# A change to a kernel

A Trainium2 kernel in raw Bass. Each change is traced through the code before it is run; then its result is given, and at the end why.

## The inputs

From the reference program:

~~~python
kernel_name = 'mk_adj_ffn_d1_adj_r2_e9e28b'
~~~

The reference program's inputs, by name, type and shape:

~~~text
x: float32 [4096, 128]
adj: int32 [4096, 4096]
L0_gnn_weight: float32 [256, 128]
L0_gnn_bias: float32 [128]
L0_ffn_Wr: float32 [128, 8]
L0_ffn_br: float32 [8]
L0_ffn_W1: float32 [8, 128, 256]
L0_ffn_b1: float32 [8, 256]
L0_ffn_W2: float32 [8, 256, 128]
L0_ffn_b2: float32 [8, 128]
L0_ffn_gamma: float32 [128]
L0_ffn_beta: float32 [128]
~~~

## The kernel

This version passes the check below.

~~~python
import math
from contextlib import ExitStack
import concourse.bass as bass
from concourse import mybir
from concourse.alu_op_type import AluOpType as ALU
F32 = mybir.dt.float32
F32R = mybir.dt.float32r
F16 = mybir.dt.float16
I32 = mybir.dt.int32
U32 = mybir.dt.uint32
ACT = mybir.ActivationFunctionType
AX = mybir.AxisListType
def gnn_moe_kernel(nc, x, adj, gnn_weight, gnn_bias, Wr, br, W1, b1, W2, b2, gamma, beta, out):
    P = 128
    Q, L = 4, 32
    N, D = x.shape
    E, _, F = W1.shape
    T = N // P
    QS = N // Q
    NB = T // 2
    BR = QS // NB
    SPLIT = 4096.0
    EPS = 1e-5
    CAPACITY = float(math.ceil(N * 1.25 / E))
    TOPK = 2
    NC = F // P
    HC = TOPK * NC
    TC = 4
    NF = T // TC
    FW = TC * P
    LAST = NB - 1
    PEEL = 5
    with ExitStack() as ctx:
        def sb(name, shape, dt=F32):
            return ctx.enter_context(nc.sbuf_tensor(name, shape, dt))
        def sem(name):
            return ctx.enter_context(nc.semaphore(name))
        adj_raw = [sb(f"adj_raw{s}", [P, Q, 2, QS], I32) for s in range(2)]
        adj_pair = sb("adj_pair", [P, Q, QS, 2], F16)
        adj_t = [sb(f"adj_t{s}", [P, Q, L, 2 * L], F16) for s in range(2)]
        deg_part = [sb(f"deg_part{s}", [P, Q, 2]) for s in range(2)]
        deg_spread = [sb(f"deg_spread{s}", [P, 2, Q, L // 2, 2]) for s in range(2)]
        xs_parts = sb("xs_parts", [P, T, 2, D], F16)
        x_res = sb("x_res", [P, T, D])
        xs = sb("xs", [P, T, D])
        xn_hi = sb("xn_hi", [P, T * P], F32R)
        xn_lo = sb("xn_lo", [P, T * P], F32R)
        w1_hi = sb("w1_hi", [P, TOPK * F], F32R)
        w1_lo = sb("w1_lo", [P, TOPK * F], F32R)
        b1_rows = sb("b1_rows", [E * NC, P])
        b1_all = sb("b1_all", [P, E * NC])
        wg = sb("wg", [P, 2, D])
        bg_row = sb("bg_row", [1, D])
        wr = sb("wr", [P, E])
        br_all = sb("br_all", [P, E])
        gamma_all = sb("gamma_all", [P, D])
        beta_all = sb("beta_all", [P, D])
        ident = sb("ident", [P, P])
        ident16 = sb("ident16", [P, P], F16)
        lane_mask = sb("lane_mask", [P, L])
        split_const = sb("split_const", [P, P])
        neg_half = sb("neg_half", [P, 8])
        eps_const = sb("eps_const", [P, 2])
        ones_col = sb("ones_col", [P, 1])
        bn6 = sb("bn6", [P, T, 6])
        mv1 = sb("mv1", [P, T, 2])
        rstd1 = sb("rstd1", [P, T])
        bn6b = sb("bn6b", [P, 2, 6])
        x2_stage = [sb(f"x2_stage{s}", [P, 2, D]) for s in range(2)]
        xn_stage = [sb(f"xn_stage{s}", [P, 2, D]) for s in range(2)]
        mv2 = [sb(f"mv2_{s}", [P, 2, 2]) for s in range(2)]
        var2 = sb("var2", [P, 2])
        rstd2 = [sb(f"rstd2_{s}", [P, 2]) for s in range(2)]
        rdeg = [sb(f"rdeg{s}", [P, 2]) for s in range(2)]
        agg_sb = sb("agg_sb", [P, 2 * P])
        xs_t = sb("xs_t", [P, 2 * P])
        route = sb("route", [P, 24, E])
        top_idx = sb("top_idx", [P, 8], U32)
        b1_sel = sb("b1_sel", [P, TOPK, NC])
        b2_sel = sb("b2_sel", [P, D])
        free2 = adj_pair[:, :, :, :].rearrange("p k s e -> p (k s e)").bitcast(F32)
        w2_sel = free2[:, 0:HC * D].rearrange("p (k d) -> p k d", k=HC)
        free = adj_raw[0][:, :, :, :].rearrange("p k e s -> p (k e s)").bitcast(F32)
        free3 = adj_t[0][:, :, :, :].rearrange("p k b r -> p (k b r)").bitcast(F32)
        hid = [[free3[:, (s * HC + k) * FW:(s * HC + k + 1) * FW] for k in range(HC)] for s in range(2)]
        w1_all = free[:, 0:E * F]
        w2_all = free[:, E * F:E * F + E * NC * D].rearrange("p (k d) -> p k d", k=E * NC)
        b2_all = free[:, E * F + E * NC * D:E * F + E * NC * D + E * D]
        free1 = adj_raw[1][:, :, :, :].rearrange("p k e s -> p (k e s)").bitcast(F32)
        def slots(n, tiles):
            return [free1[:, n * FW + s * tiles * D:n * FW + (s + 1) * tiles * D].rearrange("p (t d) -> p t d", t=tiles)
                    for s in range(2)]
        skip, ysum, centred, result = slots(0, TC), slots(2, 2), slots(3, 2), slots(4, 2)
        bn6c = [sb(f"bn6c{h}", [P, 2, 6]) for h in range(2)]
        mv3 = [sb(f"mv3_{h}", [P, 2, 2]) for h in range(2)]
        var3 = [sb(f"var3_{h}", [P, 2]) for h in range(2)]
        rstd3 = [sb(f"rstd3_{h}", [P, 2]) for h in range(2)]
        bank = [ctx.enter_context(nc.psum_tensor(f"bank{i}", [P, 512], F32)) for i in range(8)]
        p_agg = [bank[0], bank[1]]
        p_xst, p_nb, p_self, p_deg = bank[2], bank[4], bank[5], bank[5][:, 2 * P:2 * P + 2]
        p_xnt = [bank[3][:, 0:2 * P], bank[6][:, 0:2 * P]]
        p_col, p_logit, p_b1 = bank[7][:, 0:1], bank[7][:, 8:8 + E], bank[7][:, P:P + E * NC]
        p_y = [[bank[4 + 2 * s + h][:, 0:2 * P] for h in range(2)] for s in range(2)]
        x_in = sem("x_in")
        weights_in = sem("weights_in")
        eps_set = sem("eps_set")
        ones_set = sem("ones_set")
        late_in = sem("late_in")
        xn2_kept = sem("xn2_kept")
        adj_in = [[sem(f"adj_in{s}_{k}") for k in range(Q)] for s in range(2)]
        consts_done = sem("consts_done")
        pool_step = sem("pool_step")
        bn1_done = sem("bn1_done")
        stats1_done = sem("stats1_done")
        rstd1_done = sem("rstd1_done")
        norm1_done = sem("norm1_done")
        high_done = sem("high_done")
        low_done = sem("low_done")
        cast_done = sem("cast_done")
        turned = sem("turned")
        spread_done = sem("spread_done")
        agg_done = sem("agg_done")
        xst_done = sem("xst_done")
        agg_copied = sem("agg_copied")
        self_done = sem("self_done")
        nb_done = sem("nb_done")
        xst_copied = sem("xst_copied")
        self_added = sem("self_added")
        x2_done = sem("x2_done")
        bn2_done = sem("bn2_done")
        stats2_done = sem("stats2_done")
        var2_done = sem("var2_done")
        rstd2_done = sem("rstd2_done")
        norm2_done = sem("norm2_done")
        xnt_done = sem("xnt_done")
        xnt_copied = sem("xnt_copied")
        xn_lo_done = sem("xn_lo_done")
        w1_ready = sem("w1_ready")
        b1_ready = sem("b1_ready")
        beta_added = sem("beta_added")
        chain = sem("chain")
        col_summed = sem("col_summed")
        wr_scaled = sem("wr_scaled")
        b1_turned = sem("b1_turned")
        logits_done = sem("logits_done")
        exp_asked = sem("exp_asked")
        exp_done = sem("exp_done")
        sel_done = sem("sel_done")
        hid_mm_done = sem("hid_mm_done")
        gelu_done = sem("gelu_done")
        y_mm_done = sem("y_mm_done")
        skip_done = sem("skip_done")
        ysum_done = sem("ysum_done")
        bn3_done = sem("bn3_done")
        stats3_done = sem("stats3_done")
        var3_done = sem("var3_done")
        rstd3_done = sem("rstd3_done")
        centred_done = sem("centred_done")
        result_done = sem("result_done")
        stored = [sem(f"stored{h}") for h in range(2)]
        x_q = x.rearrange("(q b a) f -> q a b f", q=Q, b=T, a=L)
        out_t = out.rearrange("(q b a) f -> b q a f", q=Q, b=T, a=L)
        adj_v = adj.rearrange("(k n c e) (q s) -> n k e q c s", k=Q, n=NB, c=L, e=2, q=Q)
        block = ctx.enter_context(nc.Block())
        def x2_of(b, s):
            return x_res[:, 2 * b:2 * b + 2, :] if isinstance(b, int) and b >= LAST - 1 else x2_stage[s][:, :, :]
        def xn2_of(b, s):
            return xs[:, 2 * b:2 * b + 2, :] if isinstance(b, int) and b >= LAST - 3 else xn_stage[s][:, :, :]
        def live(b):
            return not isinstance(b, int) or 0 <= b < NB
        @block.sync
        def _(sp):
            for q in range(2):
                sp.dma_start(x_res[32 * q:32 * q + 32, :, :], x_q[q]).then_inc(x_in, 16)
            def load_adj(b, s, k):
                if not isinstance(b, int) or b >= 2:
                    sp.wait_ge(cast_done, 8 * b - 14 + 2 * k)
                for e in range(2):
                    sp.dma_start(adj_raw[s][:, k, e, :], adj_v[b, k, e]).then_inc(adj_in[s][k], 16)
            for b in range(2):
                for k in range(Q):
                    load_adj(b, b, k)
            with sp.Fori(2, NB - 1, 2) as b0:
                for s in range(2):
                    for k in range(Q):
                        load_adj(b0 + s, s, k)
            sp.wait_ge(cast_done, 8 * LAST)
            sp.dma_start(w1_all.rearrange("d (e f) -> d e f", e=E), W1.rearrange("e d f -> d e f"))\
              .then_inc(late_in, 16)
            sp.dma_start(w2_all, W2.rearrange("e (c f) d -> f (e c) d", c=NC)).then_inc(late_in, 16)
            sp.dma_start(b2_all, b2.rearrange("e d -> (e d)").partition_broadcast(P)).then_inc(late_in, 16)
            for p in range(2 * NF):
                h = p % 2
                sp.wait_ge(result_done, 2 * p + 2)
                for t in range(2):
                    sp.dma_start(out_t[2 * p + t], result[h][:, t, :]).then_inc(stored[h], 16)
            for h in range(2):
                sp.wait_ge(stored[h], 16 * 2 * NF)
        @block.scalar
        def _(act):
            for q in range(2, Q):
                act.dma_start(x_res[32 * q:32 * q + 32, :, :], x_q[q]).then_inc(x_in, 16)
            for g in range(4):
                act.wait_ge(norm1_done, 8 * (g + 1))
                act.activation(xs_parts[:, 8 * g:8 * g + 8, 0, :], xs[:, 8 * g:8 * g + 8, :], ACT.Copy)\
                   .then_inc(high_done, 1)
            def cast(s, k, e):
                act.activation(adj_pair[:, k, :, e], adj_raw[s][:, k, e, :], ACT.Copy,
                               accum_out=deg_part[s][:, k, e:e + 1]).then_inc(cast_done, 1)
            def keep_high(b, s):
                act.wait_ge(xnt_done, b + 1)
                act.activation(xn_hi[:, bass.ds(b * 2 * P, 2 * P)], p_xnt[s], ACT.Copy)\
                   .then_inc(xnt_copied, 1)
            def copies(g, s):
                if live(g):
                    act.wait_ge(xst_done, g + 1)
                    if not isinstance(g, int) or g >= 1:
                        act.wait_ge(self_done, g)
                    act.activation(xs_t[:, :], p_xst[:, 0:2 * P], ACT.Copy).then_inc(xst_copied, 1)
                if live(g - 1):
                    b = g - 1
                    act.wait_ge(agg_done, b + 1)
                    if not isinstance(b, int) or b >= 1:
                        act.wait_ge(nb_done, b)
                    act.activation(agg_sb[:, :].rearrange("p (h k a) -> p k h a", h=2, k=Q),
                                   p_agg[1 - s][:, 0:2 * P]
                                   .rearrange("p (k h a) -> p k h a", k=Q, h=2), ACT.Copy).then_inc(agg_copied, 1)
            def step(g, s):
                if live(g):
                    if not isinstance(g, int) or g >= 2:
                        act.wait_ge(spread_done, 2 * g - 2)
                    for k in range(Q):
                        act.wait_ge(adj_in[s][k], 16 * (g - s) + 32)
                        if not isinstance(g, int) or g >= 1:
                            act.wait_ge(turned, 4 * g - 3 + k)
                        cast(s, k, 0)
                        cast(s, k, 1)
                        if isinstance(g, int) and g == LAST and k == 2:
                            copies(g, s)
                if not isinstance(g, int) or g != LAST:
                    copies(g, s)
                if live(g - 4):
                    keep_high(g - 4, s)
            for g in range(PEEL):
                step(g, g % 2)
            with act.Fori(PEEL, NB - 2, 2) as g0:
                for j in range(2):
                    step(g0 + j, (PEEL + j) % 2)
            step(LAST, LAST % 2)
            keep_high(NB - 4, NB % 2)
            copies(NB, NB % 2)
            for b in range(NB - 3, NB):
                keep_high(b, b % 2)
            act.wait_ge(exp_asked, 1)
            act.activation(route[:, 2, :], route[:, 0, :], ACT.Exp, bias=route[:, 1, 0:1],
                           accum_out=route[:, 3, 0:1]).then_inc(exp_done, 1)
            act.wait_ge(exp_asked, 2)
            act.activation(route[:, 10, :], route[:, 8, :], ACT.Exp, bias=route[:, 9, 0:1],
                           accum_out=route[:, 11, 0:1]).then_inc(exp_done, 1)
            act.wait_ge(exp_asked, 3)
            act.activation(route[:, 15, 0:TOPK], route[:, 13, 0:TOPK], ACT.Exp, bias=route[:, 14, 0:1],
                           accum_out=route[:, 16, 0:1]).then_inc(exp_done, 1)
            act.activation(route[:, 22, 0:1], neg_half[:, 0:1], ACT.Gelu)
            act.wait_ge(b1_ready, 2)
            def gelus(f, s):
                for k in range(HC):
                    act.wait_ge(hid_mm_done, HC * f + k + 1)
                    if k == 0 and (not isinstance(f, int) or f >= 2):
                        act.wait_ge(y_mm_done, TC * f - TC)
                    act.activation(hid[s][k], bank[k][:, :], ACT.Gelu, bias=b1_sel[:, k // NC, k % NC:k % NC + 1])\
                       .then_inc(gelu_done, 1)
            gelus(0, 0)
            gelus(1, 1)
            with act.Fori(2, NF - 1, 2) as f0:
                gelus(f0, 0)
                gelus(f0 + 1, 1)
        @block.gpsimd
        def _(pool):
            for dst, src in (
                    (wg[:, :, :], gnn_weight.rearrange("(h f) o -> f h o", h=2)),
                    (bg_row[0:1, :], gnn_bias.unsqueeze(0)),
                    (wr[:, :], Wr),
                    (br_all[:, :], br.partition_broadcast(P)),
                    (gamma_all[:, :], gamma.partition_broadcast(P)),
                    (beta_all[:, :], beta.partition_broadcast(P)),
                    (b1_rows[:, :], b1.rearrange("e (c f) -> (e c) f", c=NC))):
                pool.dma_start(dst, src).then_inc(weights_in, 16)
            pool.memset(ident[:, :], 0.0).then_inc(pool_step, 1)
            pool.memset(neg_half[:, :], -0.5).then_inc(pool_step, 1)
            pool.memset(eps_const[:, :], EPS).then_inc(eps_set, 1)
            pool.memset(ones_col[:, :], 1.0).then_inc(ones_set, 1)
            pool.memset(split_const[:, :], SPLIT).then_inc(consts_done, 1)
            pool.wait_ge(pool_step, 2)
            pool.affine_select(out=ident[:, :], in_=ident[:, :], compare_op=ALU.not_equal, fill=1.0, base=0,
                               pattern=[[-1, P]], channel_multiplier=1).then_inc(consts_done, 1)
            pool.wait_ge(consts_done, 2)
            pool.tensor_copy(ident16[:, :], ident[:, :]).then_inc(consts_done, 1)
            pool.tensor_tensor(lane_mask[:, :], ident[:, 0:L], ident[:, L:2 * L], ALU.add).then_inc(pool_step, 1)
            for q in range(2, Q):
                pool.wait_ge(pool_step, q + 1)
                pool.tensor_tensor(lane_mask[:, :], lane_mask[:, :], ident[:, q * L:q * L + L], ALU.add)\
                    .then_inc(pool_step, 1)
            pool.wait_ge(pool_step, 5)
            for g in range(4):
                r = rstd1[:, 8 * g:8 * g + 8]
                pool.wait_ge(stats1_done, 8 * (g + 1))
                pool.tensor_scalar(r, mv1[:, 8 * g:8 * g + 8, 1], EPS, None, ALU.add).then_inc(pool_step, 1)
                pool.wait_ge(pool_step, 5 + 3 * g + 1)
                pool.tensor_tensor(r, r, neg_half[:, 0:8], ALU.pow).then_inc(pool_step, 1)
                pool.wait_ge(pool_step, 5 + 3 * g + 2)
                pool.tensor_scalar(r, r, SPLIT, None, ALU.mult).then_inc(pool_step, 1)
                pool.wait_ge(pool_step, 5 + 3 * g + 3)
                pool.engine_nop().then_inc(rstd1_done, 1)
            def step(g, s):
                if live(g - 3):
                    b = g - 3
                    pool.wait_ge(stats2_done, 2 * b + 2)
                    pool.tensor_tensor(var2[:, :], mv2[1 - s][:, :, 1], eps_const[:, 0:2], ALU.add).then_inc(var2_done, 1)
                    pool.wait_ge(var2_done, b + 1)
                    pool.tensor_tensor(rstd2[1 - s][:, :], var2[:, :], neg_half[:, 0:2], ALU.pow)\
                        .then_inc(rstd2_done, 1)
                if live(g):
                    pool.wait_ge(cast_done, 8 * g + 8)
                    if not isinstance(g, int) or g >= 2:
                        pool.wait_ge(self_done, g - 1)
                    for h in range(2):
                        pool.tensor_tensor(
                            deg_spread[s][:, h, :, :, :],
                            lane_mask[:, 16 * h:16 * h + 16].unsqueeze(1).unsqueeze(3).broadcast_to([P, Q, 16, 2]),
                            deg_part[s][:, :, :].unsqueeze(2).broadcast_to([P, Q, 16, 2]), ALU.mult)\
                            .then_inc(spread_done, 1)
                if live(g - 3):
                    pool.wait_ge(norm2_done, 2 * b + 2)
                    pool.tensor_tensor(x_res[:, bass.ds(2 * b, 2), :], x2_of(b, 1 - s),
                                       beta_all[:, :].unsqueeze(1).broadcast_to([P, 2, D]), ALU.add)\
                        .then_inc(beta_added, 1)
                    if not isinstance(b, int) or b < LAST - 3:
                        pool.tensor_copy(xs[:, bass.ds(2 * b, 2), :], xn_stage[1 - s][:, :, :]).then_inc(xn2_kept, 1)
            pool.wait_ge(weights_in, 16 * 7)
            pool.wait_ge(eps_set, 1)
            pool.wait_ge(low_done, 4)
            for g in range(PEEL):
                step(g, g % 2)
            with pool.Fori(PEEL, NB - 2, 2) as g0:
                for j in range(2):
                    step(g0 + j, (PEEL + j) % 2)
            step(NB - 1, 1)
            for g in range(NB, NB + 3):
                step(g, g % 2)
            def skips(f, s):
                pool.tensor_tensor(skip[s], xs[:, bass.ds(TC * f, TC), :],
                                   b2_sel[:, :].unsqueeze(1).broadcast_to([P, TC, D]), ALU.add)\
                    .then_inc(skip_done, 1)
            def rstds(p, h):
                pool.wait_ge(stats3_done, 2 * p + 2)
                pool.tensor_tensor(var3[h][:, :], mv3[h][:, :, 1], eps_const[:, :], ALU.add).then_inc(var3_done, 1)
                pool.wait_ge(var3_done, p + 1)
                pool.tensor_tensor(rstd3[h][:, :], var3[h][:, :], neg_half[:, 0:2], ALU.pow)\
                    .then_inc(rstd3_done, 1)
            pool.wait_ge(sel_done, 1)
            pool.wait_ge(xn2_kept, LAST - 3)
            pool.wait_ge(norm2_done, 2 * NB)
            skips(0, 0)
            skips(1, 1)
            with pool.Fori(0, NF - 3, 2) as f0:
                for s in range(2):
                    for h in range(2):
                        rstds((f0 + s) * 2 + h, h)
                    pool.wait_ge(ysum_done, (f0 + s) * 2 + 2)
                    skips(f0 + s + 2, s)
            for p in range(2 * NF - 4, 2 * NF):
                rstds(p, p % 2)
        @block.vector
        def _(dve):
            dve.wait_ge(x_in, 16 * Q)
            for b0 in range(0, T, 4):
                for b in range(b0, b0 + 4):
                    dve.bn_stats(bn6[:, b, :], x_res[:, b, :]).then_inc(bn1_done, 1)
                for b in range(b0, b0 + 4):
                    dve.wait_ge(bn1_done, b + 1)
                    dve.bn_aggr(mv1[:, b, :], bn6[:, b, :]).then_inc(stats1_done, 1)
            for g in range(4):
                dve.wait_ge(rstd1_done, g + 1)
                for b in range(8 * g, 8 * g + 8):
                    dve.tensor_scalar(xs[:, b, :], x_res[:, b, :], mv1[:, b, 0:1], rstd1[:, b:b + 1],
                                      ALU.subtract, ALU.mult).then_inc(norm1_done, 1)
            for g in range(4):
                dve.wait_ge(high_done, g + 1)
                dve.wait_ge(norm1_done, 8 * (g + 1))
                dve.tensor_tensor(xs_parts[:, 8 * g:8 * g + 8, 1, :], xs[:, 8 * g:8 * g + 8, :],
                                  xs_parts[:, 8 * g:8 * g + 8, 0, :], ALU.subtract).then_inc(low_done, 1)
            def turn(g, s, k):
                dve.wait_ge(cast_done, 8 * g + 2 * k + 2)
                dve.transpose(adj_t[s][:, k, :, :].rearrange("p b r -> p (b r)").bitcast(U32),
                              adj_pair[:, k, :, :].rearrange("p s e -> p (s e)").bitcast(U32)).then_inc(turned, 1)
            def self_term(b, s):
                dve.wait_ge(self_done, b + 1)
                if not isinstance(b, int) or 2 <= b < LAST - 1:
                    dve.wait_ge(beta_added, b - 1)
                dve.scalar_tensor_tensor(x2_of(b, s), p_self[:, 0:2 * P].rearrange("p (h d) -> p h d", h=2),
                                         1.0 / SPLIT, x_res[:, bass.ds(2 * b, 2), :], ALU.mult, ALU.add)\
                   .then_inc(self_added, 1)
                dve.reciprocal(rdeg[s][:, :], p_deg[:, 0:2]).then_inc(self_added, 1)
            def residual_and_stats(b, s):
                dve.wait_ge(nb_done, b + 1)
                dve.wait_ge(self_added, 2 * b + 2)
                for h in range(2):
                    xh = x2_of(b, s)[:, h, :]
                    dve.scalar_tensor_tensor(xh, p_nb[:, h * P:h * P + P], rdeg[s][:, h:h + 1], xh,
                                             ALU.mult, ALU.add).then_inc(x2_done, 1)
                dve.wait_ge(x2_done, 2 * b + 2)
                for h in range(2):
                    dve.bn_stats(bn6b[:, h, :], x2_of(b, s)[:, h, :]).then_inc(bn2_done, 1)
            def aggregate_stats(s):
                for h in range(2):
                    dve.bn_aggr(mv2[s][:, h, :], bn6b[:, h, :]).then_inc(stats2_done, 1)
            def normalise(b, s):
                dve.wait_ge(rstd2_done, b + 1)
                dve.wait_ge(stats2_done, 2 * b + 2)
                if not isinstance(b, int) or 2 <= b < LAST - 3:
                    dve.wait_ge(xnt_done, b - 1)
                    dve.wait_ge(xn2_kept, b - 1)
                for h in range(2):
                    dve.tensor_scalar(xn2_of(b, s)[:, h, :], x2_of(b, s)[:, h, :],
                                      mv2[s][:, h, 0:1], rstd2[s][:, h:h + 1],
                                      ALU.subtract, ALU.mult).then_inc(norm2_done, 1)
            def low_part(b, s):
                dve.wait_ge(xnt_copied, b + 1)
                cols = bass.ds(b * 2 * P, 2 * P)
                dve.tensor_tensor(xn_lo[:, cols], p_xnt[s], xn_hi[:, cols].bitcast(F32), ALU.subtract)\
                   .then_inc(xn_lo_done, 1)
            def step(g, s):
                if live(g - 3):
                    dve.wait_ge(bn2_done, 2 * g - 4)
                if live(g):
                    if not isinstance(g, int) or g >= 2:
                        dve.wait_ge(agg_done, g - 1)
                    turn(g, s, 0)
                if live(g - 3):
                    aggregate_stats(1 - s)
                if live(g):
                    turn(g, s, 1)
                    turn(g, s, 2)
                if live(g - 3):
                    normalise(g - 3, 1 - s)
                if live(g - 2):
                    residual_and_stats(g - 2, s)
                if live(g):
                    turn(g, s, 3)
                if live(g - 4):
                    low_part(g - 4, s)
                if live(g - 1):
                    self_term(g - 1, 1 - s)
            for g in range(PEEL):
                step(g, g % 2)
            with dve.Fori(PEEL, NB - 2, 2) as g0:
                for j in range(2):
                    step(g0 + j, (PEEL + j) % 2)
            step(LAST, LAST % 2)
            for b in range(NB - 3, NB):
                s = b % 2
                dve.wait_ge(bn2_done, 2 * b + 2)
                aggregate_stats(s)
                if b + 1 == LAST:
                    self_term(LAST, LAST % 2)
                    normalise(b, s)
                    low_part(NB - 4, NB % 2)
                    residual_and_stats(LAST, LAST % 2)
                elif b + 1 < LAST:
                    residual_and_stats(b + 1, 1 - s)
                    normalise(b, s)
                else:
                    normalise(b, s)
            links = [0]
            def link(ins):
                links[0] += 1
                ins.then_inc(chain, 1)
                dve.wait_ge(chain, links[0])
            def row(i, n=E):
                return route[:, i, 0:n]
            dve.wait_ge(weights_in, 16 * 7)
            dve.wait_ge(b1_turned, 1)
            dve.wait_ge(col_summed, 1)
            link(dve.tensor_copy(row(20, 1), p_col))
            dve.tensor_scalar(row(21), wr[:, :], row(20, 1), 1.0 / (N * SPLIT), ALU.mult, ALU.mult).then_inc(wr_scaled, 1)
            link(dve.tensor_copy(b1_all[:, :], p_b1))
            for b in range(NB - 3, NB):
                low_part(b, b % 2)
            dve.wait_ge(logits_done, 1)
            link(dve.tensor_tensor(row(0), p_logit, br_all[:, :], ALU.add))
            link(dve.reduce_max(row(17, 1), row(0), AX.X))
            dve.tensor_scalar(row(1, 1), row(17, 1), -1.0, None, ALU.mult).then_inc(exp_asked, 1)
            dve.wait_ge(exp_done, 1)
            link(dve.reciprocal(row(4, 1), row(3, 1)))
            link(dve.tensor_scalar(row(5), row(2), row(4, 1), None, ALU.mult))
            link(dve.reciprocal(row(7), row(5)))
            link(dve.tensor_scalar(row(18), row(7), CAPACITY / N, 1.0, ALU.mult, ALU.min))
            link(dve.tensor_tensor(row(8), row(5), row(18), ALU.mult))
            link(dve.reduce_max(row(17, 1), row(8), AX.X))
            dve.tensor_scalar(row(9, 1), row(17, 1), -1.0, None, ALU.mult).then_inc(exp_asked, 1)
            dve.wait_ge(exp_done, 2)
            link(dve.reciprocal(row(4, 1), row(11, 1)))
            link(dve.tensor_scalar(row(12), row(10), row(4, 1), None, ALU.mult))
            link(dve.max(row(13), row(12)))
            link(dve.max_index(top_idx[:, :], row(13), row(12)))
            dve.tensor_scalar(row(14, 1), row(13, 1), -1.0, None, ALU.mult).then_inc(exp_asked, 1)
            dve.wait_ge(late_in, 48)
            chosen = []
            for k in range(TOPK):
                chosen.append(dve.value_load(top_idx[0:1, k:k + 1], min_val=0, max_val=E - 1))
                dve.tensor_copy(w1_hi[:, k * F:k * F + F], w1_all[:, bass.ds(chosen[k] * F, F)]).then_inc(w1_ready, 1)
                dve.wait_ge(w1_ready, 2 * k + 1)
                dve.tensor_tensor(w1_lo[:, k * F:k * F + F], w1_all[:, bass.ds(chosen[k] * F, F)],
                                  w1_hi[:, k * F:k * F + F].bitcast(F32), ALU.subtract).then_inc(w1_ready, 1)
            for k in range(TOPK):
                dve.tensor_copy(b1_sel[:, k, :], b1_all[:, bass.ds(chosen[k] * NC, NC)])\
                   .then_inc(b1_ready, 1)
            dve.wait_ge(exp_done, 3)
            link(dve.reciprocal(row(4, 1), row(16, 1)))
            link(dve.tensor_scalar(row(19, TOPK), row(15, TOPK), row(4, 1), None, ALU.mult))
            for k in range(TOPK):
                dve.tensor_scalar(w2_sel[:, NC * k:NC * k + NC, :], w2_all[:, bass.ds(chosen[k] * NC, NC), :],
                                  route[:, 19, k:k + 1], None, ALU.mult)
            link(dve.tensor_scalar(b2_sel[:, :], b2_all[:, bass.ds(chosen[0] * D, D)], route[:, 19, 0:1], None,
                                   ALU.mult))
            dve.scalar_tensor_tensor(b2_sel[:, :], b2_all[:, bass.ds(chosen[1] * D, D)], route[:, 19, 1:2],
                                     b2_sel[:, :], ALU.mult, ALU.add).then_inc(sel_done, 1)
            def add_up(f, s, h):
                dve.wait_ge(y_mm_done, f * TC + 2 * h + 2)
                dve.wait_ge(skip_done, f + 1)
                dve.tensor_tensor(ysum[h], p_y[s][h].rearrange("p (t d) -> p t d", t=2), skip[s][:, 2 * h:2 * h + 2, :],
                                  ALU.add).then_inc(ysum_done, 1)
                dve.wait_ge(ysum_done, f * 2 + h + 1)
                for t in range(2):
                    dve.bn_stats(bn6c[h][:, t, :], ysum[h][:, t, :]).then_inc(bn3_done, 1)
            def centre(f, h):
                for t in range(2):
                    dve.bn_aggr(mv3[h][:, t, :], bn6c[h][:, t, :]).then_inc(stats3_done, 1)
                dve.wait_ge(stats3_done, f * 4 + 2 * h + 2)
                for t in range(2):
                    dve.scalar_tensor_tensor(centred[h][:, t, :], ysum[h][:, t, :], mv3[h][:, t, 0:1],
                                             gamma_all[:, :], ALU.subtract, ALU.mult).then_inc(centred_done, 1)
            def emit(f, h):
                dve.wait_ge(rstd3_done, f * 2 + h + 1)
                dve.wait_ge(centred_done, f * 4 + 2 * h + 2)
                if not isinstance(f, int) or f >= 1:
                    dve.wait_ge(stored[h], f * 32)
                for t in range(2):
                    dve.scalar_tensor_tensor(result[h][:, t, :], centred[h][:, t, :], rstd3[h][:, t:t + 1],
                                             x_res[:, bass.ds(f * TC + (2 * h + t), 1), :].rearrange("p o d -> p (o d)"),
                                             ALU.mult, ALU.add).then_inc(result_done, 1)
            def pipelined(f, s, h):
                add_up(f, s, h)
                dve.wait_ge(bn3_done, f * 4 + 2 * h + 2)
                if h == 1:
                    emit(f, 0)
                elif not isinstance(f, int) or f >= 1:
                    emit(f - 1, 1)
                centre(f, h)
            dve.wait_ge(beta_added, NB)
            for f in range(2):
                for h in range(2):
                    pipelined(f, f, h)
            with dve.Fori(2, NF - 1, 2) as f0:
                for s in range(2):
                    for h in range(2):
                        pipelined(f0 + s, s, h)
            emit(NF - 1, 1)
        @block.tensor
        def _(pe):
            pe.wait_ge(weights_in, 16 * 7)
            pe.wait_ge(consts_done, 3)
            pe.wait_ge(ones_set, 1)
            pe.transpose(p_b1, b1_rows[:, :], ident[0:E * NC, 0:E * NC]).then_inc(b1_turned, 1)
            def aggregate(g, s, tiles, k0=0, k1=Q):
                for b in tiles:
                    if isinstance(g, int) and g == 0 and b % 8 == 0:
                        pe.wait_ge(low_done, b // 8 + 1)
                    for part in range(2):
                        mm = pe.matmul(p_agg[s][:, 2 * L * k0:2 * L * k1].rearrange("p (k r) -> p k r", k=k1 - k0),
                                       xs_parts[:, b, part, :], adj_t[s][:, k0:k1, b, :],
                                       start=(b == 0 and part == 0), stop=(b == T - 1 and part == 1))
                return mm
            def turn_xs(g):
                if not isinstance(g, int) or g >= 1:
                    pe.wait_ge(xst_copied, g)
                for h in range(2):
                    for part in range(2):
                        mm = pe.matmul(p_xst[:, h * P:h * P + P],
                                       xs_parts[:, bass.ds(2 * g + h, 1), part, :].rearrange("p o d -> p (o d)"),
                                       ident16[:, :], start=(part == 0), stop=(part == 1))
                mm.then_inc(xst_done, 1)
            def own_part(g, s):
                pe.wait_ge(xst_copied, g + 1)
                if not isinstance(g, int) or g >= 1:
                    pe.wait_ge(self_added, 2 * g)
                for h in range(2):
                    pe.matmul(p_self[:, h * P:h * P + P], xs_t[:, h * P:h * P + P], wg[:, 1, :],
                              start=True, stop=False)
                    pe.matmul(p_self[:, h * P:h * P + P], split_const[0:1, :], bg_row[0:1, :],
                              start=False, stop=True)
                pe.wait_ge(spread_done, 2 * g + 2)
                for h in range(2):
                    mm = pe.matmul(p_deg[:, h:h + 1], deg_spread[s][:, h, :, :, :].rearrange("p k a e -> p (k a e)"),
                                   split_const[:, 0:1], start=True, stop=True)
                mm.then_inc(self_done, 1)
            def neighbour_part(b):
                pe.wait_ge(agg_copied, b + 1)
                if not isinstance(b, int) or b >= 1:
                    pe.wait_ge(x2_done, 2 * b)
                for h in range(2):
                    mm = pe.matmul(p_nb[:, h * P:h * P + P], agg_sb[:, h * P:h * P + P], wg[:, 0, :],
                                   start=True, stop=True)
                mm.then_inc(nb_done, 1)
            def turn_xn(b, s):
                pe.wait_ge(norm2_done, 2 * b + 2)
                first, last = (isinstance(b, int) and b == i for i in (0, LAST))
                for h in range(2):
                    mm = pe.matmul(p_col, xn2_of(b, s)[:, h, :], ones_col[:, :], start=(first and h == 0),
                                   stop=(last and h == 1))
                if last:
                    mm.then_inc(col_summed, 1)
                if not isinstance(b, int) or b >= 2:
                    pe.wait_ge(xn_lo_done, b - 1)
                for h in range(2):
                    mm = pe.transpose(p_xnt[s][:, h * P:h * P + P], xn2_of(b, s)[:, h, :], ident[:, :])
                mm.then_inc(xnt_done, 1)
            def step(g, s):
                cut = isinstance(g, int) and LAST - 1 <= g <= LAST
                if live(g):
                    pe.wait_ge(turned, 4 * g + (2 if cut else 4))
                    if not isinstance(g, int) or g >= 2:
                        pe.wait_ge(agg_copied, g - 1)
                    if cut:
                        aggregate(g, s, range(T), 0, 2)
                    else:
                        aggregate(g, s, range(T // 2))
                if live(g - 1):
                    neighbour_part(g - 1)
                if live(g - 3):
                    turn_xn(g - 3, 1 - s)
                if live(g):
                    if cut:
                        pe.wait_ge(turned, 4 * g + 3)
                        aggregate(g, s, range(T), 2, 3)
                    if not isinstance(g, int) or g < LAST:
                        own_part(g, s)
                        turn_xs(g + 1)
                    if cut:
                        pe.wait_ge(turned, 4 * g + 4)
                        aggregate(g, s, range(T), 3, 4).then_inc(agg_done, 1)
                    else:
                        aggregate(g, s, range(T // 2, T)).then_inc(agg_done, 1)
            pe.wait_ge(low_done, 1)
            turn_xs(0)
            for g in range(PEEL):
                step(g, g % 2)
            with pe.Fori(PEEL, NB - 4, 2) as g0:
                for j in range(2):
                    step(g0 + j, (PEEL + j) % 2)
            for g in range(NB - 3, NB):
                step(g, g % 2)
            own_part(LAST, LAST % 2)
            neighbour_part(LAST)
            for b in range(NB - 3, NB):
                turn_xn(b, b % 2)
            pe.wait_ge(wr_scaled, 1)
            pe.matmul(p_logit, split_const[:, :], route[:, 21, :], start=True, stop=True).then_inc(logits_done, 1)
            pe.wait_ge(xn_lo_done, NB)
            def hidden(f):
                for k in range(HC):
                    if isinstance(f, int) and f == 0 and k % NC == 0:
                        pe.wait_ge(w1_ready, 2 * (k // NC) + 2)
                    if not isinstance(f, int) or f >= 1:
                        pe.wait_ge(gelu_done, HC * f - HC + k + 1)
                    ks, cols = slice(k * P, k * P + P), bass.ds(f * FW, FW)
                    pe.matmul(bank[k][:, :], w1_hi[:, ks], xn_hi[:, cols], start=True, stop=False)
                    pe.matmul(bank[k][:, :], w1_hi[:, ks], xn_lo[:, cols], start=False, stop=False)
                    pe.matmul(bank[k][:, :], w1_lo[:, ks], xn_hi[:, cols], start=False, stop=True)\
                        .then_inc(hid_mm_done, 1)
            def combine(f, s):
                if not isinstance(f, int) or f >= 2:
                    pe.wait_ge(ysum_done, f * 2 - 2)
                pe.wait_ge(gelu_done, HC * f + HC)
                for t in range(TC):
                    for k in range(HC):
                        mm = pe.matmul(p_y[s][t // 2][:, t % 2 * P:t % 2 * P + P], hid[s][k][:, t * P:t * P + P],
                                       w2_sel[:, k, :], start=(k == 0), stop=(k == HC - 1))
                    mm.then_inc(y_mm_done, 1)
            hidden(0)
            hidden(1)
            pe.wait_ge(sel_done, 1)
            combine(0, 0)
            hidden(2)
            combine(1, 1)
            hidden(3)
            combine(2, 0)
            with pe.Fori(3, NF - 2, 2) as f0:
                hidden(f0 + 1)
                combine(f0, 1)
                hidden(f0 + 2)
                combine(f0 + 1, 0)
            combine(NF - 1, 1)
_INS = ['x', 'adj', 'L0_gnn_weight', 'L0_gnn_bias', 'L0_ffn_Wr', 'L0_ffn_br', 'L0_ffn_W1', 'L0_ffn_b1',
        'L0_ffn_W2', 'L0_ffn_b2', 'L0_ffn_gamma', 'L0_ffn_beta']
_OUTS = [((4096, 128), 'float32')]
def kernel(**inputs):
    import numpy as _np
    import concourse.bacc as _bacc
    from concourse import mybir as _mybir
    from concourse.bass_utils import run_bass_kernel_spmd as _run
    nc = _bacc.Bacc("TRN2", target_bir_lowering=False, num_devices=1, dynamic_dma_scratch_size=8192)
    arrays, args = {}, []
    for name in _INS:
        a = _np.ascontiguousarray(inputs[name])
        arrays[f"in_{name}_dram"] = a
        args.append(nc.dram_tensor(f"in_{name}_dram", a.shape, _mybir.dt.from_np(a.dtype), kind="ExternalInput").ap())
    for i, (shape, dtype) in enumerate(_OUTS):
        dt = _mybir.dt.from_np(_np.dtype(dtype))
        args.append(nc.dram_tensor(f"out_{i}_dram", shape, dt, kind="ExternalOutput").ap())
    gnn_moe_kernel(nc, *args)
    r = _run(nc, [arrays], core_ids=[0])
    return r.results[0]["out_0_dram"]
~~~

## The check

Each version is built for the chip and then run in the instruction-level simulator with its race detector on. The run must end, and the outputs must be finite and agree with the reference within bounds. A version can fail by a data race, a semaphore race, a deadlock, NaN or inf, wrong values, a read of memory that it has not written, or a refusal by the build. The simulator fills memory that was never written with NaN and refuses most reads of bytes that still belong to an earlier tile.

## Change 1, to the kernel above

~~~diff
--- before.py
+++ after.py
@@ -90,7 +90,8 @@
         def slots(n, tiles):
             return [free1[:, n * FW + s * tiles * D:n * FW + (s + 1) * tiles * D].rearrange("p (t d) -> p t d", t=tiles)
                     for s in range(2)]
-        skip, ysum, centred, result = slots(0, TC), slots(2, 2), slots(3, 2), slots(4, 2)
+        skip, ysum, centred = slots(0, TC), slots(2, 2), slots(3, 2)
+        result = [slots(4 + s, 2) for s in range(2)]
         bn6c = [sb(f"bn6c{h}", [P, 2, 6]) for h in range(2)]
         mv3 = [sb(f"mv3_{h}", [P, 2, 2]) for h in range(2)]
         var3 = [sb(f"var3_{h}", [P, 2]) for h in range(2)]
@@ -157,7 +158,7 @@
         rstd3_done = sem("rstd3_done")
         centred_done = sem("centred_done")
         result_done = sem("result_done")
-        stored = [sem(f"stored{h}") for h in range(2)]
+        stored = [[sem(f"stored{s}_{h}") for h in range(2)] for s in range(2)]
         x_q = x.rearrange("(q b a) f -> q a b f", q=Q, b=T, a=L)
         out_t = out.rearrange("(q b a) f -> b q a f", q=Q, b=T, a=L)
         adj_v = adj.rearrange("(k n c e) (q s) -> n k e q c s", k=Q, n=NB, c=L, e=2, q=Q)
@@ -190,12 +191,13 @@
             sp.dma_start(w2_all, W2.rearrange("e (c f) d -> f (e c) d", c=NC)).then_inc(late_in, 16)
             sp.dma_start(b2_all, b2.rearrange("e d -> (e d)").partition_broadcast(P)).then_inc(late_in, 16)
             for p in range(2 * NF):
-                h = p % 2
-                sp.wait_ge(result_done, 2 * p + 2)
+                s, h = p // 2 % 2, p % 2
                 for t in range(2):
-                    sp.dma_start(out_t[2 * p + t], result[h][:, t, :]).then_inc(stored[h], 16)
-            for h in range(2):
-                sp.wait_ge(stored[h], 16 * 2 * NF)
+                    sp.wait_ge(result_done, 2 * p + t + 1)
+                    sp.dma_start(out_t[2 * p + t], result[s][h][:, t, :]).then_inc(stored[s][h], 16)
+            for s in range(2):
+                for h in range(2):
+                    sp.wait_ge(stored[s][h], 16 * NF)
         @block.scalar
         def _(act):
             for q in range(2, Q):
@@ -462,9 +464,9 @@
                 dve.wait_ge(bn2_done, 2 * b + 2)
                 aggregate_stats(s)
                 if b + 1 == LAST:
-                    self_term(LAST, LAST % 2)
                     normalise(b, s)
                     low_part(NB - 4, NB % 2)
+                    self_term(LAST, LAST % 2)
                     residual_and_stats(LAST, LAST % 2)
                 elif b + 1 < LAST:
                     residual_and_stats(b + 1, 1 - s)
@@ -481,15 +483,15 @@
             dve.wait_ge(weights_in, 16 * 7)
             dve.wait_ge(b1_turned, 1)
             dve.wait_ge(col_summed, 1)
-            link(dve.tensor_copy(row(20, 1), p_col))
-            dve.tensor_scalar(row(21), wr[:, :], row(20, 1), 1.0 / (N * SPLIT), ALU.mult, ALU.mult).then_inc(wr_scaled, 1)
+            dve.tensor_scalar(row(21), wr[:, :], p_col, 1.0 / (N * SPLIT), ALU.mult, ALU.mult).then_inc(wr_scaled, 1)
             link(dve.tensor_copy(b1_all[:, :], p_b1))
-            for b in range(NB - 3, NB):
-                low_part(b, b % 2)
+            low_part(NB - 3, (NB - 3) % 2)
             dve.wait_ge(logits_done, 1)
             link(dve.tensor_tensor(row(0), p_logit, br_all[:, :], ALU.add))
             link(dve.reduce_max(row(17, 1), row(0), AX.X))
             dve.tensor_scalar(row(1, 1), row(17, 1), -1.0, None, ALU.mult).then_inc(exp_asked, 1)
+            for b in range(NB - 2, NB):
+                low_part(b, b % 2)
             dve.wait_ge(exp_done, 1)
             link(dve.reciprocal(row(4, 1), row(3, 1)))
             link(dve.tensor_scalar(row(5), row(2), row(4, 1), None, ALU.mult))
@@ -530,6 +532,7 @@
                 dve.wait_ge(skip_done, f + 1)
                 dve.tensor_tensor(ysum[h], p_y[s][h].rearrange("p (t d) -> p t d", t=2), skip[s][:, 2 * h:2 * h + 2, :],
                                   ALU.add).then_inc(ysum_done, 1)
+            def statistics(f, h):
                 dve.wait_ge(ysum_done, f * 2 + h + 1)
                 for t in range(2):
                     dve.bn_stats(bn6c[h][:, t, :], ysum[h][:, t, :]).then_inc(bn3_done, 1)
@@ -540,22 +543,23 @@
                 for t in range(2):
                     dve.scalar_tensor_tensor(centred[h][:, t, :], ysum[h][:, t, :], mv3[h][:, t, 0:1],
                                              gamma_all[:, :], ALU.subtract, ALU.mult).then_inc(centred_done, 1)
-            def emit(f, h):
+            def emit(f, s, h, t):
                 dve.wait_ge(rstd3_done, f * 2 + h + 1)
                 dve.wait_ge(centred_done, f * 4 + 2 * h + 2)
-                if not isinstance(f, int) or f >= 1:
-                    dve.wait_ge(stored[h], f * 32)
-                for t in range(2):
-                    dve.scalar_tensor_tensor(result[h][:, t, :], centred[h][:, t, :], rstd3[h][:, t:t + 1],
-                                             x_res[:, bass.ds(f * TC + (2 * h + t), 1), :].rearrange("p o d -> p (o d)"),
-                                             ALU.mult, ALU.add).then_inc(result_done, 1)
+                if not isinstance(f, int) or f >= 2:
+                    dve.wait_ge(stored[s][h], (f - s) * 16)
+                dve.scalar_tensor_tensor(result[s][h][:, t, :], centred[h][:, t, :], rstd3[h][:, t:t + 1],
+                                         x_res[:, bass.ds(f * TC + (2 * h + t), 1), :].rearrange("p o d -> p (o d)"),
+                                         ALU.mult, ALU.add).then_inc(result_done, 1)
             def pipelined(f, s, h):
+                before = (f, s, 0) if h == 1 else (f - 1, 1 - s, 1)
                 add_up(f, s, h)
+                if h == 1 or not isinstance(f, int) or f >= 1:
+                    emit(*before, 0)
+                statistics(f, h)
                 dve.wait_ge(bn3_done, f * 4 + 2 * h + 2)
-                if h == 1:
-                    emit(f, 0)
-                elif not isinstance(f, int) or f >= 1:
-                    emit(f - 1, 1)
+                if h == 1 or not isinstance(f, int) or f >= 1:
+                    emit(*before, 1)
                 centre(f, h)
             dve.wait_ge(beta_added, NB)
             for f in range(2):
@@ -565,7 +569,8 @@
                 for s in range(2):
                     for h in range(2):
                         pipelined(f0 + s, s, h)
-            emit(NF - 1, 1)
+            emit(NF - 1, 1, 1, 0)
+            emit(NF - 1, 1, 1, 1)
         @block.tensor
         def _(pe):
             pe.wait_ge(weights_in, 16 * 7)
@@ -612,21 +617,22 @@
                     mm = pe.matmul(p_nb[:, h * P:h * P + P], agg_sb[:, h * P:h * P + P], wg[:, 0, :],
                                    start=True, stop=True)
                 mm.then_inc(nb_done, 1)
-            def turn_xn(b, s):
+            def sum_up(b, s):
+                first, last = (isinstance(b, int) and b == i for i in (0, LAST))
                 pe.wait_ge(norm2_done, 2 * b + 2)
-                first, last = (isinstance(b, int) and b == i for i in (0, LAST))
                 for h in range(2):
                     mm = pe.matmul(p_col, xn2_of(b, s)[:, h, :], ones_col[:, :], start=(first and h == 0),
                                    stop=(last and h == 1))
                 if last:
                     mm.then_inc(col_summed, 1)
+            def turn_xn(b, s):
                 if not isinstance(b, int) or b >= 2:
                     pe.wait_ge(xn_lo_done, b - 1)
                 for h in range(2):
                     mm = pe.transpose(p_xnt[s][:, h * P:h * P + P], xn2_of(b, s)[:, h, :], ident[:, :])
                 mm.then_inc(xnt_done, 1)
             def step(g, s):
-                cut = isinstance(g, int) and LAST - 1 <= g <= LAST
+                cut = isinstance(g, int) and LAST - 2 <= g <= LAST
                 if live(g):
                     pe.wait_ge(turned, 4 * g + (2 if cut else 4))
                     if not isinstance(g, int) or g >= 2:
@@ -638,9 +644,10 @@
                 if live(g - 1):
                     neighbour_part(g - 1)
                 if live(g - 3):
+                    sum_up(g - 3, 1 - s)
                     turn_xn(g - 3, 1 - s)
                 if live(g):
-                    if cut:
+                    if isinstance(g, int) and g == LAST:
                         pe.wait_ge(turned, 4 * g + 3)
                         aggregate(g, s, range(T), 2, 3)
                     if not isinstance(g, int) or g < LAST:
@@ -648,7 +655,7 @@
                         turn_xs(g + 1)
                     if cut:
                         pe.wait_ge(turned, 4 * g + 4)
-                        aggregate(g, s, range(T), 3, 4).then_inc(agg_done, 1)
+                        aggregate(g, s, range(T), 3 if g == LAST else 2, 4).then_inc(agg_done, 1)
                     else:
                         aggregate(g, s, range(T // 2, T)).then_inc(agg_done, 1)
             pe.wait_ge(low_done, 1)
@@ -662,10 +669,13 @@
                 step(g, g % 2)
             own_part(LAST, LAST % 2)
             neighbour_part(LAST)
-            for b in range(NB - 3, NB):
+            for b in range(NB - 3, NB - 1):
+                sum_up(b, b % 2)
                 turn_xn(b, b % 2)
+            sum_up(LAST, LAST % 2)
             pe.wait_ge(wr_scaled, 1)
             pe.matmul(p_logit, split_const[:, :], route[:, 21, :], start=True, stop=True).then_inc(logits_done, 1)
+            turn_xn(LAST, LAST % 2)
             pe.wait_ge(xn_lo_done, NB)
             def hidden(f):
                 for k in range(HC):
~~~

### Trace

1. Hunks in order.
 - `result` becomes `[slots(4 + s, 2) ...]`: four buffers in `free1` (`adj_raw[1]`).
 - `stored` becomes four semaphores `[s][h]`.
 - SP store loop: `result_done` waited per tile, final waits `16 * NF`.
 - DVE tail: `self_term(LAST)` moves behind `normalise(14)` and `low_part(12)`.
 - `row(20)` copy removed; `p_col` (bank 7) is the pointer scalar. `low_part(14)` and `low_part(15)` move behind the first `exp_asked`.
 - `add_up` split into `add_up` and `statistics`; `emit` takes one tile `t`.
 - PE: `turn_xn` split into `sum_up` and `turn_xn`; `cut` now covers g = 13, 14, 15; only 15 has three parts; `turn_xn(LAST)` goes behind the logits matmul.

2. Sizes. N=4096 gives T=32, NB=16, LAST=15; D=128, FW=512, NF=8. `free1` has 4*2*1024 = 8192 words. `skip` takes 0 to 1023, `ysum` 1024 to 1535, `centred` 1536 to 2047, `result[0]` 2048 to 2559, `result[1]` 2560 to 3071. No overlap, and inside the tensor. The old contents are adjacency data, last read by the casts of g=15. DVE turns of g=15 wait `cast_done`, and all result writes come later on DVE. Closed.

3. Store counts. p = 2f+h, so `s = p // 2 % 2` is f % 2. Each (s,h) gets four f values, two DMAs each: 4*32 = 128 = `16 * NF`. The emit wait is `(f - s) * 16`: f=2,s=0 gives 32; f=3,s=1 gives 32; f=4 gives 64; f=7 gives 96 (f=1,3,5 at 32 each). Each equals the full sum of earlier DMAs for that buffer.
 Loop entry: `pipelined(f0, 0, 0)` with f0=2 has before = (1, 1, 1), so the wait is 0, trivially met; f=1 is the first user of `result[1][1]`, so none is needed.

4. Can the wait for t=1 be met by the wrong DMAs? At f=2, t=0 passes at 32, then its store may add up to 16 before the t=1 wait at 32. That store is issued only after `result_done`, which follows the first wait; so both old DMAs had fully landed already. The Trainium skill's warning that two in-flight DMAs can fill a shared count applies to a wait below the sum; here the sum of every DMA issued before the first wait is demanded. The second wait repeats a fact DVE already holds. Closed.

5. `result_done` order. DVE emits (0,0) t0,t1 in pipelined(0,0,1), then (0,1) in pipelined(1,1,0), and so on; the last two are (7,1). The count after tile (p,t) is 2p+t+1, exactly SP's wait. A store of t=0 reads other bytes than the t=1 write.

6. The final pipeline's hazards. `pipelined(f,s,h)` is add_up, emit t0, bn_stats, wait, emit t1, centre.
 - `bn_stats` reads `ysum[h]` behind `wait_ge(ysum_done, f * 2 + h + 1)`: moved with it.
 - `rstd3[h]` is overwritten by the pool only after `stats3_done` of centre(f,h); the emits of (f-1,h) are earlier in DVE order, both tiles. Closed.
 - `centred[h]` is rewritten in centre(f,h), after both emits that read the former data.
 - Deadlock? emit(f,0) needs `rstd3_done` 2f+1; pool needs `stats3_done` 4f+2 from centre(f,0), already issued. Before that, pool waits `ysum_done` of f-1 and does skips(f+1). All earlier on DVE. emit(f-1,1) needs centre(f-1,1), also earlier. Closed.

7. `cut` at g=13. PE's loop `Fori(5, 12, 2)` covers 5 to 12, so 13 to 15 are ints. Step 13 waits `turned` 54, i.e. k=0,1 turned, and multiplies all 32 tiles into columns 0:128 of `p_agg[1]`. Then neighbour_part(12), sum_up(10), turn_xn(10), own_part(13), turn_xs(14), then `turned` 56 and k=2..4 into 128:256. Does the second start flag harm the first half? It clears bits of the bank, not data, and the first group had ended; the columns are disjoint. `xs_parts` was complete long before.
 For g=14 the same; for g=15, `turned` 63 then columns 128:192, then 64 and 192:256. `agg_done` is still on the last matmul, so the act copy sees all. `turn(15,1,0)` waits `agg_done` 14, past aggregate 13, so `adj_t[1]` is free.
 Deadlock: the first half waits for less than formerly demanded of the uncut step; the later wait 4g+4 needs turn(g,3), which follows normalise(g-3) and residual(g-2) on DVE. Those need `nb_done` g-1 from PE step g-1 and `rstd2_done`, no PE work of the second half. Closed.

8. DVE tail. b=13: aggregate, residual(14), normalise(13). b=14: aggregate, normalise(14), low_part(12), self_term(15), residual(15). low_part(12) needs `xnt_copied` 13, from keep_high(12), from turn_xn(12) in PE step 15. self_term(15) needs `self_done` 16 from own_part(15). PE's own_part(15) needs `self_added` 30, from self_term(14) in DVE step 15; neighbour_part(15) needs `x2_done` 30 from residual(14) and `agg_copied` 16, which act issues after keep_high(12). None waits on self_term(15) except residual(15). normalise(14) needs `rstd2_done` 15; pool step 17 first passes `norm2_done` 28 in step 16, normalise(13). Closed.

9. PE tail. sum_up(13); turn_xn(13) needs `xn_lo_done` 12; sum_up(14) needs `norm2_done` 30; turn_xn(14) needs `xn_lo_done` 13, low_part(12), before self_term(15). sum_up(15) needs normalise(15), which hangs on `nb_done` 16 (earlier on PE). Then `col_summed`, DVE scales, `wr_scaled`, logits. turn_xn(15) needs `xn_lo_done` 14: low_part(13) stands before DVE's `logits_done` wait and needs `xnt_copied` 14, available from turn_xn(13). So no cycle. Bank 6 is free of both readers then, since low_part(13) followed keep_high(13).
 low_part(14) and low_part(15) follow `exp_asked` 1; act does keep_high(15) before its exp wait, with xnt_done 16 from turn_xn(15). PE's `xn_lo_done` 16 still guards hidden(0) over bank 3. Closed. `norm2_done` left turn_xn, but sum_up of the same b precedes it on PE each time.

10. `p_col` as scalar. It is [P,1] fp32 in PSUM, read by VectorE, whose only tensor input is `wr` in SBUF; the Trainium skill says pointer scalars do not even count toward the one-PSUM-input limit. `wait_ge(col_summed, 1)` precedes. `row(20)` has no reader left. `link` counts at trace time, so one fewer link stays consistent.
 Bank 7: after `wr_scaled` the PE writes `p_logit` while DVE reads `p_b1` in the same bank. Is this new? `tensor_scalar` with `wr_scaled` stood directly before the `p_b1` copy, and the logits matmul directly followed that wait, in the former text too; the pair is unchanged, with disjoint columns. On silicon this is a same-bank exposure by the Trainium skill's PSUM rule; the change neither adds nor widens it, and the former version is stated to pass.

11. Weighing. Values are the same sums in another grouping by column, so no numeric shift. The riskiest new accesses are the doubled result buffers, closed by `dve.wait_ge(stored[s][h], (f - s) * 16)`, and the late turn_xn(15), closed by low_part(13) before `logits_done`. What remains is the unchanged bank 7 neighbourhood and the repeated DMA wait. The forecast is a pass.

Verdict before the run: it passes the check (chance of passing: 88 in 100).

### Result

The version failed with a data race.

~~~text
PsumBankConflict: PSUM bank conflict (core 0): PE WRITE(bank7) and the earlier DVE READ(bank7) both use PSUM bank 7, partitions 0-31, and nothing orders them: the earlier instruction is DVE instruction #339 and engine PE is only synchronized with DVE instructions through #338.
Prior Instruction I-1355 : DVE TensorCopy out=[dt.float32@b1_all_set:[[16, 128], [1, 16]]] in=[dt.float32@bank7_set+128:[[512, 128], [1, 16]]]  update:S[chain]++1
Current Instruction I-3011 :  PE Matmult wait:S[wr_scaled]>=1 out=[dt.float32@bank7_set+8:[[512, 128], [1, 8]]] in=[dt.float32@route_set+168:[[192, 128], [1, 8]], dt.float32@split_const_set:[[128, 128], [1, 128]]] start_tensor_calc=True stop_tensor_calc=True tile_size=(128, 128) tile_position=(0, 0)  update:S[logits_done]++1
~~~

## Trying a fix

Step 10 found this pair and wrongly excused it. `wr_scaled`, carried by DVE #338, releases PE's `p_logit` matmul (I-3011), while #339, the `p_b1` copy (I-1355), is uncovered in bank 7, partitions 0-31. The copy must finish before that signal, and here it starts after `col_summed`.

~~~diff
--- before.py
+++ after.py
@@ -484,6 +484,6 @@
             dve.wait_ge(b1_turned, 1)
             dve.wait_ge(col_summed, 1)
+            link(dve.tensor_copy(b1_all[:, :], p_b1))
             dve.tensor_scalar(row(21), wr[:, :], p_col, 1.0 / (N * SPLIT), ALU.mult, ALU.mult).then_inc(wr_scaled, 1)
-            link(dve.tensor_copy(b1_all[:, :], p_b1))
             low_part(NB - 3, (NB - 3) % 2)
             dve.wait_ge(logits_done, 1)
~~~

With the copy and its `chain` wait ahead of `tensor_scalar`, `wr_scaled` implies that both DVE reads of bank 7 have ended. The `col_summed` wait still keeps the copy behind PE's `p_col` writes. The link count is unchanged, and the copy needs nothing from the logits, so no cycle arises. A fault elsewhere, such as in the regrouped stores, could still have been hidden; the waits recounted there look sound. Chance of passing: 91 in 100.

The patched version passed the check.

The run confirms that the reordered copy passes with the rest of change 1 in place; it ran in the simulator only, not on a chip. The patch cures the fault, because the added order is the missing one. It gives up only that `tensor_scalar` may be issued before the copy has ended; the copy and the logits matmul may not overlap in any correct version that keeps both in bank 7. The sentence "The copy must finish before that signal" is too strict: a separate signal of the copy, awaited before the logits matmul, would also serve.

## Why change 1 failed

The deciding rule is the Trainium skill's PSUM page: two engines must not touch one bank and quadrant at once, even at disjoint columns. Where the accesses overlap, a chip raises `PSUM_COLLISION` and can return wrong `b1_all` data.

In the passing kernel `turn_xn(15)` stood before the matmul. Its wait for `xn_lo_done` 14 was met by `low_part(13)`, issued after the copy's `link` wait. Moving `turn_xn(LAST, LAST % 2)` removed that cover.

The trace in hindsight. Step 10 went wrong. It found the exact pair and the rule, then closed it with "the pair is unchanged" and "the change neither adds nor widens it", leaning on the former version passing. It compared only the adjacent lines and did not ask which other wait had ordered the copy before the matmul.

Step 9 had the missing fact in hand, "turn_xn(15) needs `xn_lo_done` 14", but used it only to rule out a deadlock and to free bank 6. It did not set down that moving `turn_xn(15)` takes this wait away from in front of the logits matmul.

Step 11 repeats the error as "unchanged bank 7 neighbourhood". The semaphore counts of step 9 hold, and the patched version leaves them as they are.

To carry over. When a change moves an instruction group with its semaphore wait past another instruction on the same engine, list everything that wait had ordered indirectly, including reads of other data in the same PSUM bank. An unchanged adjacent pair may have been protected only by the moved wait.
